# A change to a kernel

A Trainium2 kernel in raw Bass. Each change is traced through the code before it is run; then its result is given, and at the end why.

## The inputs

From the reference program:

~~~python
kernel_name = 'mk_conv_preact_d4_conv_nhwc128_r2_569a6b'
~~~

The reference program's inputs, by name, type and shape:

~~~text
x: float32 [1, 256, 256, 64]
L0_conv_mask: float32 [1, 256, 256]
L0_conv_norm_g: float32 [64]
L0_conv_norm_b: float32 [64]
L0_conv_Wl: float32 [64, 64]
L0_conv_Wr: float32 [64, 64]
L0_conv_Wlg: float32 [64, 64]
L0_conv_Wrg: float32 [64, 64]
L0_conv_Wog: float32 [64, 64]
L0_conv_out_norm_g: float32 [64]
L0_conv_out_norm_b: float32 [64]
L0_conv_Wout: float32 [64, 64]
L1_conv_mask: float32 [1, 256, 256]
L1_conv_norm_w: float32 [64]
L1_conv_norm_b: float32 [64]
L1_conv_w_left: float32 [64, 64]
L1_conv_w_right: float32 [64, 64]
L1_conv_w_lgate: float32 [64, 64]
L1_conv_w_rgate: float32 [64, 64]
L1_conv_w_ogate: float32 [64, 64]
L1_conv_onorm_w: float32 [64]
L1_conv_onorm_b: float32 [64]
L1_conv_w_out: float32 [64, 64]
L2_conv_Wa1: float32 [64, 16]
L2_conv_ba1: float32 [16]
L2_conv_Wa2: float32 [64, 16]
L2_conv_ba2: float32 [16]
L2_conv_Wb1: float32 [64, 16]
L2_conv_bb1: float32 [16]
L2_conv_Wb2: float32 [64, 16]
L2_conv_bb2: float32 [16]
L2_conv_ln2_g: float32 [16]
L2_conv_ln2_b: float32 [16]
L2_conv_Wg: float32 [64, 64]
L2_conv_bg: float32 [64]
L2_conv_Wz: float32 [16, 64]
L2_conv_bz: float32 [64]
L3_conv_ln_in_w: float32 [64]
L3_conv_ln_in_b: float32 [64]
L3_conv_Wga: float32 [64, 64]
L3_conv_bga: float32 [64]
L3_conv_Wla: float32 [64, 64]
L3_conv_bla: float32 [64]
L3_conv_Wgb: float32 [64, 64]
L3_conv_bgb: float32 [64]
L3_conv_Wlb: float32 [64, 64]
L3_conv_blb: float32 [64]
L3_conv_ln_o_w: float32 [64]
L3_conv_ln_o_b: float32 [64]
L3_conv_Wgo: float32 [64, 64]
L3_conv_bgo: float32 [64]
L3_conv_Wlo: float32 [64, 64]
L3_conv_blo: float32 [64]
~~~

## The kernel

This version passes the check below. Parts that the changes do not touch are left out, as marked.

~~~python
from contextlib import ExitStack
import numpy as np
import concourse.bass as bass
from concourse import mybir
F32 = mybir.dt.float32
BF16 = mybir.dt.bfloat16
F16 = mybir.dt.float16
ALU = mybir.AluOpType
ACT = mybir.ActivationFunctionType
AXIS = mybir.AxisListType
P = 128
S = 256
C = 64
HALF = S // 2
CH = 512
NCH = HALF * S // CH
ROWS = CH // S
SEG = 16
SCH = SEG // ROWS
BODY = 2 * SCH
BATCH = 8
R_PART, R_ONE = 32, 96
EPS = 1e-5
FIRST = 16
LN_SET = "natural_log_exp_and_others"
V_LN_G, V_LN_B, V_ON_G, V_ON_B, V_GATE_B, V_OUT_B, NVEC = range(7)
class Counter:
    def __init__(self, handle, base):
        self.sem, self.base = handle, base
    def __call__(self, n):
        return n + self.base
    def advance(self, n):
        self.base += n
def build(nc, a, out):
    with ExitStack() as ctx:
        def sb(name, shape, dt=F32):
            return ctx.enter_context(nc.sbuf_tensor(name, shape, dt))
        def counter(name, base=FIRST):
            return Counter(ctx.enter_context(nc.semaphore(name)), base)
# ... lines 40 to 48 left out
        ps = [ctx.enter_context(nc.psum_tensor(f"ps{n}", [P, 2, 512], F32)) for n in range(4)]
        c = {n: counter(n) for n in (
            "fold_vec", "fold_mm", "fold_act", "stat_done", "z_done", "sq_done", "var_done", "log_done", "r_done", "r_part", "r_split", "spread_done",
            "xn_done", "hi_done", "lo_done", "proj_done", "gate_mm_done", "sig_done", "gate_done", "masked", "lr_done", "pair_read",
            "tr_done", "tr_copied", "tri_done", "packed", "o_copied", "o_stored", "o_moved",
            "ln_stat", "ln_root", "ln_scale", "centered", "scaled", "wt_done", "wt_copied", "gated",
            "out_mm_done", "u_cleared", "out_gated", "x_new", "counted", "aggregated")}
        for n, ring in (("const_in", 1), ("x_in", 8), ("lr_out", 2), ("gate_out", 4), ("lr_in", 2),
# ... lines 57 to 66 left out
def start_counters(nc, c, k, a):
    with nc.Block() as block:
        @block.sync
        def _(sp):
            for name, counter in c.items():
                sp.sem_inc(counter.sem, counter.base)
def first_statistics(nc, a, c, k):
# ... lines 74 to 76 left out
    with ExitStack() as ctx:
        xin = ctx.enter_context(nc.sbuf_tensor("xin", [P, 4, wide], F32))
        block = ctx.enter_context(nc.Block())
        @block.sync
        def _(sp):
            with sp.Fori(0, turns // 4) as t:
                for s in range(4):
                    sp.wait_ge(c["stat_done"].sem, c["stat_done"](t * 4 + s - 3))
                    sp.dma_start(xin[:, s, :], x[:, bass.ds((t * 4 + s) * wide, wide)]).then_inc(c[f"xc_in{s}"].sem, 16)
            for name in lasting:
                sp.dma_start(k[name][:], a[name]).then_inc(c["const_in0"].sem, 16)
            sp.wait_ge(c["const_in0"].sem, c["const_in0"](16 * len(lasting)))
        @block.vector
        def _(dve):
            with dve.Fori(0, turns // 4) as t:
                for s in range(4):
                    load = c[f"xc_in{s}"]
                    dve.wait_ge(load.sem, load(t * 16 + 16))
                    for q in range(4):
                        last = dve.bn_stats(k["gn_stats"][:, bass.ds(t * 16 + s * 4 + q, 1), :].rearrange("p a b -> p (a b)"),
                                            xin[:, s, q * CH:(q + 1) * CH])
                    last.then_inc(c["stat_done"].sem, 1)
# ... lines 99 to 102 left out
def layer(nc, n, kind, a, x, x_new, c, k, ps):
# ... lines 104 to 106 left out
    H = 16 if kind == "plain" else C
    HG = 16 if low == BF16 else 8
    left_right = a[f"left_right{n}"]
    with ExitStack() as ctx:
        shapes = ({"w_heads": ([P, 2, S], F16), "w_gate": ([P, 2, P], F16), "largest": ([P, 3], F32), "spread": ([P, BATCH, P], BF16)}
                  if normed_in else {"w_proj": ([P, 640], F32)})
        w = {**k, **{name: ctx.enter_context(nc.sbuf_tensor(f"{name}{n}", *shape)) for name, shape in shapes.items()}}
# ... lines 114 to 120 left out
                def _(pe):
                    fold.multiply_statistics(pe)
                    fold.multiply_bias(pe)
                    fold.center_output(pe)
                block.scalar(fold.root)
                @block.vector
                def _(dve):
                    fold.scale_and_shift(dve)
                    fold.scale_output(dve)
                    fold.take_output(dve)
                    fold.plain_weights(dve)
            fold.finish()
            project_plain(nc, n, HG, x, a["gate"], left_right, c, w, ps)
    with ExitStack() as ctx:
        O = ctx.enter_context(nc.sbuf_tensor(f"O{n}", [P, 2, HALF, 2, H], F32))
        triangle(nc, n, not masked, low, H, HG, left_right, O, c, k, ps)
        output(nc, n, masked, H, O, x, a["gate"], x_new, c, k, ps)
class Fold:
    def __init__(self, nc, ctx, n, kind, a, c, k, ps):
# ... lines 140 to 146 left out
        self.k = k = {**k, **{name: ctx.enter_context(nc.sbuf_tensor(f"{name}_{n}", shape, F32)) for name, shape in shapes}}
# ... lines 148 to 160 left out
        order = (["mean", "var"] + (["shift"] if self.normed_in else []) + ["bias"] + ([] if self.normed_in else ["plain_bias"])
                 + ([] if self.masked else ["centered"]) + (["weights", "sizes", "largest"] if self.normed_in else []))
        self.mm_of = {name: at + 1 for at, name in enumerate(order)}
        self.first = 8 if self.normed_in else 6
# ... lines 165 to 170 left out
    def load(self, sp):
        for dst, src in self.loads:
            sp.dma_start(dst, src).then_inc(self.loaded.sem, 16)
    def counted(self, ins):
        self.mm_count += 1
        ins.then_inc(self.mm.sem, 1)
    def step(self, dve, ins):
        self.steps += 1
        ins.then_inc(self.done.sem, 1)
        dve.wait_ge(self.done.sem, self.done(self.steps))
    def multiply_statistics(self, pe):
        k = self.k
        pe.wait_ge(self.done.sem, self.done(1))
        self.counted(pe.matmul(self.P_MEAN[:, 0:1], k["pool_w"][:], self.mean, start=True, stop=True))
        pe.wait_ge(self.done.sem, self.done(4))
        self.counted(pe.matmul(self.P_VAR[:, 0:1], k["pool_w"][:], self.power, start=True, stop=True))
        if self.normed_in:
            pe.wait_ge(self.done.sem, self.done(6))
            self.counted(pe.matmul(self.P_SHIFT[:, 0:1], k["basis"][:], self.shift, start=True, stop=True))
# ... lines 190 to 203 left out
    def multiply_weights(self, pe):
        k = self.k
        pe.wait_ge(self.done.sem, self.done(self.weights_scaled))
        for lo, hi, bank in ((0, 512, self.P_PROJ), (512, 640, self.P_GATE)):
            w = hi - lo
            pe.matmul(bank[:, 0:w], k["basis"][:], k["w_scaled"][:, lo:hi], start=True, stop=False)
            pe.matmul(bank[:, 0:w], k["ln_sel"][:], k["w_raw"][:, lo:hi], start=False, stop=False)
            last = pe.matmul(bank[:, 0:w], k["last_row"][:], k["b_rows"][:, lo:hi], start=False, stop=True)
        self.counted(last)
    def turn_sizes(self, pe):
        pe.wait_ge(self.done.sem, self.done(self.sized))
        self.counted(pe.transpose(self.P_SIZE[0:3, :], self.k["size"][:], self.k["ident"][:]))
    def spread_sizes(self, pe):
        pe.wait_ge(self.done.sem, self.done(self.on_diagonal))
        self.counted(pe.matmul(self.P_LARGEST, self.k["ones3"][:], self.k["size_diag"][:], start=True, stop=True))
    def center_output(self, pe):
        if not self.masked:
            pe.wait_ge(self.done.sem, self.done(self.out_scaled))
            self.counted(pe.matmul(self.P_CENTER, self.k["h_center"][:], self.k["w_out"][:], start=True, stop=True))
    def root(self, act):
        act.wait_ge(self.mm.sem, self.mm(self.mm_of["var"]))
        act.activation(self.std, self.P_VAR[:, 0:1], ACT.Sqrt, bias=self.k["unit"][:, 2:3]).then_inc(self.rooted.sem, 1)
    def scale_and_shift(self, dve):
# ... lines 227 to 232 left out
        step(dve, dve.tensor_copy(self.group_mean, self.P_MEAN[:, 0:1]))
        step(dve, dve.tensor_tensor(self.off, self.mean, self.group_mean, ALU.subtract))
        step(dve, dve.scalar_tensor_tensor(self.power, self.off, self.off, self.var, ALU.mult, ALU.add))
        dve.wait_ge(self.rooted.sem, self.rooted(1))
        step(dve, dve.reciprocal(self.scale, self.std))
        step(dve, dve.scalar_tensor_tensor(self.shift, self.group_mean, -1.0, self.scale, ALU.mult, ALU.mult))
    def plain_weights(self, dve):
        k, step, mm = self.k, self.step, self.mm
        step(dve, dve.tensor_copy(k["w_proj"][:], k["w_raw"][:]))
        dve.wait_ge(mm.sem, mm(self.mm_of["plain_bias"]))
        step(dve, dve.tensor_copy(k["mask"][:].rearrange("p g b i -> p (g b i)"), self.P_PROJ))
    def centering(self, dve):
        k, step, mm = self.k, self.step, self.mm
        step(dve, dve.tensor_scalar(k["center"][:], k["basis"][:], self.scale, None, ALU.mult))
        dve.wait_ge(mm.sem, mm(self.mm_of["shift"]))
        step(dve, dve.tensor_tensor(k["shift"][:], self.P_SHIFT[:, 0:1], k["unit"][:, 0:1], ALU.add))
    def normed_weights(self, dve, beside):
        k, mm, vec = self.k, self.mm, self.k["vec"]
        def step(ins):
            self.step(dve, ins)
# ... lines 253 to 277 left out
        for w, halves in ((k["w_both"][:].rearrange("p a e -> p (a e)"), k["w_heads"]), (folded[:, CH:640], k["w_gate"])):
            step(dve.tensor_copy(halves[:, 0, :], w))
            step(dve.tensor_tensor(halves[:, 1, :], w, halves[:, 0, :], ALU.subtract))
        step(dve.tensor_copy(k["spread"][:].rearrange("p a b -> p (a b)"), k["spread_in"]))
    def scale_output(self, dve):
        k, step, mm, vec = self.k, self.step, self.mm, self.k["vec"]
        assert self.steps == self.first
        dve.wait_ge(self.loaded.sem, self.loaded(16 * len(self.loads)))
        if not self.masked:
            dve.wait_ge(mm.sem, mm(self.mm_of["bias"]))
            step(dve, dve.tensor_tensor(k["out_bias"][:], self.P_BIAS, vec[:, V_OUT_B:V_OUT_B + 1], ALU.add))
            step(dve, dve.tensor_scalar(k["w_out"][:], k["w_out"][:], vec[:, V_ON_G:V_ON_G + 1], None, ALU.mult))
    def take_output(self, dve):
        k, mm = self.k, self.mm
        if self.masked:
            dve.wait_ge(mm.sem, mm(self.mm_of["bias"]))
            self.step(dve, dve.tensor_copy(k["mask"][:].rearrange("p g b i -> p b g i"), self.P_TURN.rearrange("p (b g i) -> p b g i", b=2, g=2)))
        else:
            dve.wait_ge(mm.sem, mm(self.mm_of["centered"]))
            self.step(dve, dve.tensor_copy(k["w_out"][:], self.P_CENTER))
    def finish(self):
        assert self.steps == self.all_steps
        self.loaded.advance(16 * len(self.loads))
        self.mm.advance(self.mm_count)
        self.rooted.advance(1)
        self.done.advance(self.steps)
SEG_PARTS = 8
def store_part(sp, left_right, stage, seg, HG, part, done):
    lr, kb, g = part // 4, part // 2 % 2, part % 2
    groups = left_right[lr].rearrange("n k b s e -> k n b s e")
    src = stage[:, g, kb, lr, :, :]
    dst = groups[:, :, kb, bass.ds(seg + g * (S // SEG // 2), 1), :].rearrange("k n s e -> k n (s e)")
    sp.dma_start(dst, src).then_inc(done.sem, 16)
def project(nc, n, kind, low, HG, x, a, left_right, c, k, ps):
    LOAD, CENTER, VARIANCE, SPLIT, NORM = 16, 14, 13, 5, 4
    masked, gate = kind != "normed", a["gate"]
    with ExitStack() as ctx:
        def sb(name, shape, dt=F32):
            return ctx.enter_context(nc.sbuf_tensor(f"{name}_{n}", shape, dt))
        xs, zs, sq = sb("xs", [P, 8, CH]), sb("zs", [P, 16, CH]), sb("sq", [P, 2, CH])
        log_var, r, r_rest, r_mid = (sb(name, [2 * BATCH, CH], dt) for name, dt in
                                     (("log_var", F32), ("r", F32), ("r_rest", F32), ("r_mid", BF16)))
        r_terms = sb("r_terms", [P, 2, CH], BF16)
        xn, hi, lo = sb("xn", [P, 2, CH]), sb("hi", [P, 8, CH], F16), sb("lo", [P, 8, CH], F16)
        sig, gates = sb("sig", [P, 4, CH]), sb("gates", [P, 4, CH])
        paired = low == BF16
        stage = sb("stage", [P, 2, 2, 2, 2, C // HG, SEG * HG], low)
        Z, VAR, R, GATE = ps[0][:, 0, :], ps[0][0:2 * BATCH, 1, :], ps[1][:, 0, :], ps[1][:, 1, :]
        PAIR = [ps[2], ps[3]]
        AHEAD_Z = [Z, GATE]
        pair_read = c["pair_read"] if masked else c["lr_done"]
        fold = Fold(nc, ctx, n, kind, a, c, {**k, "spread_in": xn[:].rearrange("p a b -> p (a b)")}, ps)
        block = ctx.enter_context(nc.Block())
        bodies = NCH // BODY
        def pair(row, a):
            return PAIR[row].rearrange("p g (b a e) -> p (g b) a e", b=2, a=2)[:, :, a, :]
        def staged(b, q, row):
            at = q % SCH * ROWS + row
            return stage[:, b].rearrange("p g b l n (h i) -> p (g b) (l n) h i", h=HG)[:, :, :, :, at]
        def bodies_of(eng, step):
            with eng.Fori(0, bodies - 1) as i:
                for q in range(BODY):
                    step(i, q, lambda lead: True)
            for q in range(BODY):
                step(bodies - 1, q, lambda lead: q + lead < BODY)
        @block.sync
        def _(sp):
            def load(i, q):
                m = i * BODY + q
                sp.wait_ge(c["z_done"].sem, c["z_done"](m - 6))
                sp.dma_start(xs[:, q % 8:q % 8 + 2, :].rearrange("p a b -> p (a b)"),
                             x[:, bass.ds(m * CH, 2 * CH)]).then_inc(c[f"x_in{q % 8 // 2}"].sem, 16)
            def store_gate(i, q):
                m = i * BODY + q
                sp.wait_ge(c["gate_done"].sem, c["gate_done"](m + 2))
                sp.dma_start(gate[:, bass.ds(m * CH, 2 * CH)],
                             gates[:, q % 4:q % 4 + 2, :].rearrange("p a b -> p (a b)")).then_inc(c[f"gate_out{q % 4 // 2}"].sem, 16)
            def store_parts(i, q):
                if q % SCH < SEG_PARTS // 2:
                    seg = q // SCH - 1
                    if q % SCH == 0:
                        sp.wait_ge(c["lr_done"].sem, c["lr_done"]((i * BODY + q) * 2))
                    for part in (q % SCH * 2, q % SCH * 2 + 1):
                        store_part(sp, left_right, stage[:, seg % 2], i * 2 + seg, HG, part, c[f"lr_out{seg % 2}"])
            def step(i, q, more, first=False):
                if q % 2 == 0 and more(LOAD):
                    load(i, q + LOAD)
                if not (first and q < SCH):
                    store_parts(i, q)
                if q % 2 == 1:
                    store_gate(i, q - 1)
            load(0, 0)
            fold.load(sp)
            for q in range(2, LOAD, 2):
                load(0, q)
            for q in range(BODY):
                step(0, q, lambda lead: True, first=True)
            with sp.Fori(1, bodies - 1) as i:
                for q in range(BODY):
                    step(i, q, lambda lead: True)
            for q in range(BODY):
                step(bodies - 1, q, lambda lead: q + lead < BODY)
            for q in range(SEG_PARTS // 2):
                store_parts(bodies, q)
            for s in range(2):
                sp.wait_ge(c[f"gate_out{s}"].sem, c[f"gate_out{s}"](16 * NCH // 4))
            for s in range(2):
                sp.wait_ge(c[f"lr_out{s}"].sem, c[f"lr_out{s}"](16 * SEG_PARTS * bodies))
        @block.tensor
        def _(pe):
            def center(i, q, bank, readers):
                m = i * BODY + q
                load = c[f"x_in{q % 8 // 2}"]
                pe.wait_ge(load.sem, load(i * 32 + (q // 8 + 1) * 16))
                pe.wait_ge(c["sq_done"].sem, c["sq_done"](readers))
                pe.matmul(bank, k["center"][:], xs[:, q % 8, :], start=True, stop=True).then_inc(c["z_done"].sem, 1)
            def variance(i, q):
                m = i * BODY + q
                pe.wait_ge(c["sq_done"].sem, c["sq_done"](m + 1))
                at = q % BATCH
                if at == 0:
                    batch = i * (BODY // BATCH) + q // BATCH
                    pe.wait_ge(c["log_done"].sem, c["log_done"](batch))
                w = k["var_w"][:, 2 * (BATCH - 1 - at):2 * (2 * BATCH - 1 - at)]
                pe.matmul(VAR, w, sq[:, q % 2, :], start=(at == 0), stop=(at == BATCH - 1)).then_inc(c["var_done"].sem, 1)
            def spread(i, q):
                m = i * BODY + q
                b = q // BATCH
                pe.wait_ge(c["r_split"].sem, c["r_split"](i * (BODY // BATCH) + b + 1))
                pe.wait_ge(c["xn_done"].sem, c["xn_done"](m))
                pe.matmul(R, k["spread"][:, q % BATCH, :], r_terms[:, b % 2, :], start=True, stop=True).then_inc(c["spread_done"].sem, 1)
            def heads(i, q, row):
                m = i * BODY + q
                if row == 0:
                    pe.wait_ge(c["lo_done"].sem, c["lo_done"](m + 1))
                pe.wait_ge(pair_read.sem, pair_read(m * 2 + row - 1))
                for kb in range(2):
                    at = row * S + kb * P
                    for step, (tokens, part) in enumerate(((hi, 0), (lo, 0), (hi, 1))):
                        for g in range(2):
                            half = slice(g * C, g * C + C)
                            last = pe.matmul(PAIR[row][:, g, kb * S:kb * S + S], tokens[half, q % 8, at:at + P],
                                             k["w_heads"][half, part, :], start=(step == 0), stop=(step == 2))
                last.then_inc(c["proj_done"].sem, 1)
            def out_gate(i, q):
                m = i * BODY + q
                pe.wait_ge(c["gate_done"].sem, c["gate_done"](m))
                pe.matmul(GATE, k["w_gate"][:, 0, :], hi[:, q % 8, :], start=True, stop=False)
                pe.matmul(GATE, k["w_gate"][:, 0, :], lo[:, q % 8, :], start=False, stop=False)
                pe.matmul(GATE, k["w_gate"][:, 1, :], hi[:, q % 8, :], start=False, stop=True).then_inc(c["gate_mm_done"].sem, 1)
            def step(i, q, more):
                if more(NORM):
                    spread(i, q + NORM)
                if more(CENTER):
                    center(i, q + CENTER, Z, i * BODY + q + CENTER)
                heads(i, q, 0)
                heads(i, q, 1)
                out_gate(i, q)
                if more(VARIANCE):
                    variance(i, q + VARIANCE)
            fold.multiply_statistics(pe)
            pe.wait_ge(fold.done.sem, fold.done(8))
            between = {0: (fold.multiply_bias, fold.center_output), 1: (fold.multiply_weights,), 4: (fold.turn_sizes,),
                       5: (fold.spread_sizes,)}
            for q in range(CENTER):
                center(0, q, AHEAD_Z[q % 2], q - 1)
                if q > 0:
                    variance(0, q - 1)
                for part in between.get(q, ()):
                    part(pe)
                if q >= CENTER - NORM:
                    spread(0, q - (CENTER - NORM))
            pe.wait_ge(fold.done.sem, fold.done(fold.all_steps))
            bodies_of(pe, step)
        @block.scalar
        def _(act):
            def square(i, q, bank):
                m = i * BODY + q
                act.wait_ge(c["z_done"].sem, c["z_done"](m + 1))
                act.wait_ge(c["xn_done"].sem, c["xn_done"](m - 15))
                act.activation(zs[:, q % 16, :], bank, ACT.Identity, bias=k["shift"][:])
                act.wait_ge(c["var_done"].sem, c["var_done"](m - 1))
                act.activation(sq[:, q % 2, :], bank, ACT.Square, bias=k["shift"][:]).then_inc(c["sq_done"].sem, 1)
            def root(i, b):
                batch = i * (BODY // BATCH) + b
                act.preload_act_table_set(LN_SET)
                act.wait_ge(c["var_done"].sem, c["var_done"](batch * BATCH + BATCH))
                act.activation(log_var[:], VAR, ACT.Ln, bias=k["unit"][0:2 * BATCH, 2:3]).then_inc(c["log_done"].sem, 1)
                act.wait_ge(c["log_done"].sem, c["log_done"](batch + 1))
                act.wait_ge(c["r_split"].sem, c["r_split"](batch))
                act.activation(r[:], log_var[:], ACT.Exp, scale=-0.5).then_inc(c["r_done"].sem, 1)
            def gate_pair(i, q, row):
                m = i * BODY + q
                slot = (2 * q + row) % 4
                act.wait_ge(c["proj_done"].sem, c["proj_done"](m * 2 + row + 1))
                act.wait_ge(c["lr_done"].sem, c["lr_done"](m * 2 + row - 3))
                act.activation(sig[:, slot, :].rearrange("p (c e) -> p c e", c=4), pair(row, 0),
                               ACT.Sigmoid, scale=k["largest"][:, 0:1]).then_inc(c["sig_done"].sem, 1)
            def root_step(i, q, more):
                if more(VARIANCE) and (q + VARIANCE) % BATCH == BATCH - 1:
                    root(i, (q + VARIANCE) // BATCH)
            def step(i, q, more):
                m = i * BODY + q
                if more(CENTER):
                    square(i, q + CENTER, Z)
                gate_pair(i, q, 0)
                gate_pair(i, q, 1)
                root_step(i, q, more)
                act.wait_ge(c["gate_mm_done"].sem, c["gate_mm_done"](m + 1))
                stored = c[f"gate_out{q % 4 // 2}"]
                act.wait_ge(stored.sem, stored(i * 64 + q // 4 * 16))
                act.activation(gates[:, q % 4, :], GATE, ACT.Sigmoid, scale=k["largest"][:, 2:3]).then_inc(c["gate_done"].sem, 1)
            fold.root(act)
            act.wait_ge(fold.done.sem, fold.done(8))
            for q in range(CENTER):
                square(0, q, AHEAD_Z[q % 2])
                if q == BATCH:
                    root(0, 0)
            start = (2 * BATCH - 1 - VARIANCE) % BATCH + 1
            for q in range(start):
                step(0, q, lambda lead: True)
            with act.Fori(0, bodies - 2) as i:
                for q in range(start, start + BODY):
                    step(i, q, lambda lead: True)
            for q in range(start, 2 * BODY):
                step(bodies - 2, q, lambda lead: q + lead < 2 * BODY)
        @block.vector
        def _(dve):
            def split_r(i, b):
                batch = i * (BODY // BATCH) + b
                parts, split = c["r_part"], c["r_split"]
                terms = [r_terms[R_PART * part:R_PART * part + 2 * BATCH, b % 2, :] for part in range(3)]
                dve.wait_ge(c["r_done"].sem, c["r_done"](batch + 1))
                dve.wait_ge(c["spread_done"].sem, c["spread_done"](batch * BATCH - BATCH))
                dve.tensor_copy(terms[0], r[:]).then_inc(parts.sem, 1)
                dve.wait_ge(parts.sem, parts(batch * 3 + 1))
                dve.tensor_tensor(r_rest[:], r[:], terms[0], ALU.subtract).then_inc(parts.sem, 1)
                dve.wait_ge(parts.sem, parts(batch * 3 + 2))
                dve.tensor_copy(r_mid[:], r_rest[:]).then_inc(parts.sem, 1)
                dve.wait_ge(parts.sem, parts(batch * 3 + 3))
                dve.tensor_copy(terms[1], r_mid[:])
                dve.tensor_tensor(terms[2], r_rest[:], r_mid[:], ALU.subtract).then_inc(split.sem, 1)
                dve.wait_ge(split.sem, split(batch + 1))
            def clear_r_terms():
                dve.memset(r_terms[:], 0.0).then_inc(c["r_part"].sem, 1)
                dve.wait_ge(c["r_part"].sem, c["r_part"](1))
                dve.memset(r_terms[R_ONE:R_ONE + 1, :, :], 1.0).then_inc(c["r_part"].sem, 1)
                c["r_part"].advance(2)
            def norm(i, q):
                m = i * BODY + q
                dve.wait_ge(c["spread_done"].sem, c["spread_done"](m + 1))
                dve.wait_ge(c["lo_done"].sem, c["lo_done"](m - 1))
                if masked:
                    dve.wait_ge(c["gate_mm_done"].sem, c["gate_mm_done"](m - 7))
                    dve.tensor_tensor(hi[:, q % 8, :], zs[:, q % 16, :], R, ALU.mult).then_inc(c["hi_done"].sem, 1)
                dve.tensor_tensor(xn[:, q % 2, :], zs[:, q % 16, :], R, ALU.mult).then_inc(c["xn_done"].sem, 1)
                dve.wait_ge(c["xn_done"].sem, c["xn_done"](m + 1))
                if not masked:
                    dve.wait_ge(c["gate_mm_done"].sem, c["gate_mm_done"](m - 7))
                    dve.tensor_copy(hi[:, q % 8, :], xn[:, q % 2, :]).then_inc(c["hi_done"].sem, 1)
                dve.wait_ge(c["hi_done"].sem, c["hi_done"](m + 1))
                dve.tensor_tensor(lo[:, q % 8, :], xn[:, q % 2, :], hi[:, q % 8, :], ALU.subtract).then_inc(c["lo_done"].sem, 1)
            def left_and_right(i, q):
                m = i * BODY + q
                b = q // SCH
                if q % SCH == 0 and not masked:
                    dve.wait_ge(c[f"lr_out{b}"].sem, c[f"lr_out{b}"](i * 16 * SEG_PARTS))
                for row in range(ROWS):
                    factor = sig[:, (2 * q + row) % 4, :].rearrange("p (c n h) -> p c n h", c=4, h=HG)
                    dst = factor if masked else staged(b, q, row)
                    dve.wait_ge(c["sig_done"].sem, c["sig_done"](m * 2 + row + 1))
                    dve.scalar_tensor_tensor(dst, pair(row, 1).rearrange("p c (n h) -> p c n h", h=HG),
                                             k["largest"][:, 1:2], factor, ALU.mult, ALU.mult).then_inc(pair_read.sem, 1)
            def step(i, q, more):
                if more(NORM):
                    norm(i, q + NORM)
                if more(SPLIT) and (q + SPLIT) % BATCH == 0:
                    split_r(i, (q + SPLIT) // BATCH)
                left_and_right(i, q)
            fold.scale_and_shift(dve)
            fold.centering(dve)
            fold.scale_output(dve)
            fold.normed_weights(dve, beside=clear_r_terms)
            split_r(0, 0)
            for q in range(NORM):
                norm(0, q)
            bodies_of(dve, step)
        if masked:
            @block.gpsimd
            def _(pool):
                def mask_pair(i, q, row):
                    m = i * BODY + q
                    b = q // SCH
                    if q % SCH == 0 and row == 0:
                        pool.wait_ge(c[f"lr_out{b}"].sem, c[f"lr_out{b}"](i * 16 * SEG_PARTS))
                    pool.wait_ge(c["pair_read"].sem, c["pair_read"](m * 2 + row + 1))
                    product = sig[:, (2 * q + row) % 4, :].rearrange("p (a n h) -> p a n h", a=4, h=HG)
                    by_g = k["mask"][:].rearrange("p g b i -> p (g b) i")
                    mk = by_g[:, :, bass.ds(m * ROWS + row, 1)].unsqueeze(3).to_broadcast([P, 4, P // HG, HG])
                    pool.tensor_tensor(staged(b, q, row), product, mk,
                                       ALU.mult).then_inc(c["lr_done"].sem, 1)
# ... lines 579 to 606 left out
    c["r_part"].advance(3 * batches)
    for name in ("z_done", "sq_done", "var_done", "spread_done", "xn_done", "hi_done", "lo_done", "gate_mm_done", "gate_done"):
        c[name].advance(NCH)
    for name in ("proj_done", "sig_done", "lr_done") + (("pair_read",) if masked else ()):
        c[name].advance(2 * NCH)
def project_plain(nc, n, HG, x, gate, left_right, c, k, ps):
    with ExitStack() as ctx:
        def sb(name, shape, dt=F32):
            return ctx.enter_context(nc.sbuf_tensor(f"{name}_{n}", shape, dt))
# ... lines 616 to 618 left out
        TILES, GATE = [ps[0][:, q, :] for q in range(2)], [ps[1][:, q, :] for q in range(2)]
# ... lines 620 to 623 left out
            def load(i, q):
                m = i * BODY + q
                sp.wait_ge(c["xn_done"].sem, c["xn_done"](m - 7))
                sp.dma_start(xs[:, q % 8, :], x[:, bass.ds(m * CH, CH)]).then_inc(c[f"x_in{q % 8}"].sem, 16)
            def store(i, q):
                m = i * BODY + q
                sp.wait_ge(c["gate_done"].sem, c["gate_done"](m + 1))
                sp.dma_start(gate[:, bass.ds(m * CH, CH)], gates[:, q % 4, :]).then_inc(c[f"gate_out{q % 4}"].sem, 16)
                if q % SCH == SCH - 1:
                    sp.wait_ge(c["lr_done"].sem, c["lr_done"](m + 1))
                    b = q // SCH
                    for part in range(SEG_PARTS):
                        store_part(sp, left_right, stage[:, b], i * 2 + b, HG, part, c[f"lr_out{b}"])
# ... lines 637 to 666 left out
            def affine(i, q):
                m = i * BODY + q
                load = c[f"x_in{q % 8}"]
                dve.wait_ge(load.sem, load(i * 32 + (q // 8 + 1) * 16))
                dve.wait_ge(c["gate_mm_done"].sem, c["gate_mm_done"](m - 3))
                dve.tensor_scalar(xn[:, q % 4, :], xs[:, q % 8, :], k["gn"][:, 6:7], k["gn"][:, 7:8],
                                  ALU.mult, ALU.add).then_inc(c["xn_done"].sem, 1)
            def multiply(i, q):
                m = i * BODY + q
                dve.wait_ge(c["proj_done"].sem, c["proj_done"](m + 1))
                dve.wait_ge(c["sig_done"].sem, c["sig_done"](m - 1))
                dve.tensor_tensor(biased[:, q % 2].rearrange("p a b -> p (a b)"), TILES[q % 2],
                                  k["mask"][:].rearrange("p g b i -> p (g b i)"), ALU.add).then_inc(c["masked"].sem, 1)
                dve.wait_ge(c["masked"].sem, c["masked"](m + 1))
                dve.wait_ge(c["lr_done"].sem, c["lr_done"](m - 1))
                dve.tensor_tensor(product[:, q % 2], biased[:, q % 2, :, 0:C], biased[:, q % 2, :, C:P],
                                  ALU.mult).then_inc(c["sig_done"].sem, 1)
# ... lines 684 to 722 left out
def triangle(nc, n, turned, low, H, HG, left_right, O, c, k, ps):
    turns = H // HG // 2
    rounded_first = low == BF16
    RING = 2 if turned else 4
    with ExitStack() as ctx:
        left = ctx.enter_context(nc.sbuf_tensor(f"left{n}", [P, 2, 2, S // SEG, HG * SEG], low))
        right = ctx.enter_context(nc.sbuf_tensor(f"right{n}", [P, 2, 2, S // SEG, HG * SEG], low))
        packed = ctx.enter_context(nc.sbuf_tensor(f"packed{n}", [P, RING, 2, S], low))
        rounded = ctx.enter_context(nc.sbuf_tensor(f"rounded{n}", [P, 4, 2 * S], BF16)) if rounded_first else None
        right_t = ctx.enter_context(nc.sbuf_tensor(f"right_t{n}", [P, 2, 2, S], F32)) if turned else None
        block = ctx.enter_context(nc.Block())
        def channel(t, s, h):
            return t * (2 * HG) + (s * HG + h)
        def rows_of(block, s, h):
            return block[:, s].rearrange("p b s (h i) -> p b s h i", h=HG)[:, :, :, h, :]
        def rounded_of(slot):
            return rounded[:, slot].rearrange("p (b g i) -> p b g i", b=2, g=2)
        def o_of(ch):
            return O[:].rearrange("p b i g h -> p b g i h")[:, :, :, :, bass.ds(ch, 1)].rearrange("p b g i h -> p b g (i h)")
        @block.sync
        def _(sp):
            with sp.Fori(0, turns) as t:
                for s in range(2):
                    sp.wait_ge(c["tri_done"].sem, c["tri_done"](channel(t, s, 0) - HG))
                    for lr, dst in ((0, left), (1, right)):
                        sp.dma_start(dst[:, s].rearrange("p b s e -> p (b s e)"),
                                     left_right[lr, bass.ds(t * 2 + s, 1)].rearrange("n k b s e -> k (n b s e)")
                                     ).then_inc(c[f"lr_in{s}"].sem, 16)
        @block.tensor
        def _(pe):
            def turn(t, s, h):
                ch = channel(t, s, h)
                pe.wait_ge(c["packed"].sem, c["packed"](ch + 1))
                pe.wait_ge(c["tr_copied"].sem, c["tr_copied"](ch - 1))
                for kb in range(2):
                    for jb in range(2):
                        at = kb * S + jb * P
                        last = pe.transpose(ps[2 + h % 2][:, 0, at:at + P],
                                            packed[:, h % RING, jb, kb * P:kb * P + P], k["ident"][:])
                last.then_inc(c["tr_done"].sem, 1)
# ... lines 763 to 789 left out
            def pack(t, s, h):
                ch = channel(t, s, h)
                if h == 0:
                    load = c[f"lr_in{s}"]
                    dve.wait_ge(load.sem, load(t * 32 + 32))
                free = c["tr_done"] if turned else c["tri_done"]
                dve.wait_ge(free.sem, free(ch + 1 - RING))
                dve.tensor_copy(packed[:, h % RING].rearrange("p b (s i) -> p b s i", i=SEG),
                                rows_of(right, s, h)).then_inc(c["packed"].sem, 1)
            def turned_copy(t, s, h):
                ch = channel(t, s, h)
                dve.wait_ge(c["tr_done"].sem, c["tr_done"](ch + 1))
                dve.wait_ge(c["tri_done"].sem, c["tri_done"](ch - 1))
                dve.tensor_copy(right_t[:, h % 2].rearrange("p b j -> p (b j)"),
                                ps[2 + h % 2][:, 0, :]).then_inc(c["tr_copied"].sem, 1)
            def spread_out(ch):
                dve.wait_ge(c["o_copied"].sem, c["o_copied"](ch + 1))
                dve.tensor_copy(o_of(ch), rounded_of(ch % 4)).then_inc(c["o_stored"].sem, 1)
# ... lines 808 to 827 left out
            def _(pool):
                with pool.Fori(0, turns) as t:
                    for s in range(2):
                        for h in range(0, HG, 2):
                            ch = channel(t, s, h)
                            pool.wait_ge(c["o_copied"].sem, c["o_copied"](ch + 1))
                            pool.tensor_copy(o_of(ch), rounded_of(h % 4)).then_inc(c["o_moved"].sem, 1)
# ... lines 835 to 854 left out
def output(nc, n, gate_first, H, O, x, gate, x_new, c, k, ps):
    counted = n < 3
    HH = 2 * H
    BATCHES = 2 if gate_first else 4
    BATCH = BODY // BATCHES
    TOK = 2 * ROWS * BATCH
    STAT, CENTER, SCALE, TURN, GATED, OUTMM, OUTGATED = BATCH + 6, 5, 4, 3, 2, 1 if gate_first else 2, 1
    LOAD_X, LOAD_G = 4, 6 if gate_first else 5
    RING = 4
    with ExitStack() as ctx:
        def sb(name, shape, dt=F32):
            return ctx.enter_context(nc.sbuf_tensor(f"out_{name}_{n}", shape, dt))
        xs, gs, xo = sb("xs", [P, RING, CH]), sb("gs", [P, RING, CH]), sb("xo", [P, RING, CH])
        centered = sb("centered", [P, RING, 2, 4, H]) if gate_first else None
        scaled = sb("scaled", [P, RING, 2, 4, H])
        if gate_first:
            u = sb("u", [P, RING, CH])
        else:
            u, og = sb("u", [P, RING, CH]), sb("og", [P, RING, CH])
        bn = sb("bn", [P, BATCHES, 2, TOK, 3])
        std, rs = sb("std", [P, BATCHES, 2 * TOK]), sb("rs", [P, BATCHES, 2, TOK])
        TURNED, OUT = [ps[q // 2][0:HH, q % 2, :] for q in range(4)], [ps[2 + q // 2][:, q % 2, :] for q in range(4)]
        block = ctx.enter_context(nc.Block())
        bodies = NCH // BODY
        rows = O[:].rearrange("p b i g h -> p b (i g) h")
        def per_token(values, q):
            at = q % BATCH * 2 * ROWS
            return values[:, q // BATCH % BATCHES, :, at:at + 2 * ROWS, :].to_broadcast([P, 2, 2 * ROWS, H])
        def bodies_of(eng, step):
            with eng.Fori(0, bodies - 1) as i:
                for q in range(BODY):
                    step(i, q, lambda lead: True)
            for q in range(BODY):
                step(bodies - 1, q, lambda lead: q + lead < BODY)
        @block.sync
        def _(sp):
            def load_x(i, q):
                m = i * BODY + q
                free = c["out_mm_done"] if gate_first else c["x_new"]
                sp.wait_ge(free.sem, free(m - 3))
                sp.dma_start(xs[:, q % RING, :], x[:, bass.ds(m * CH, CH)]).then_inc(c[f"xc_in{q % RING}"].sem, 16)
            def load_g(i, q):
                m = i * BODY + q
                free = c["gated"] if gate_first else c["out_gated"]
                sp.wait_ge(free.sem, free(m - 3))
                sp.dma_start(gs[:, q % RING, :], gate[:, bass.ds(m * CH, CH)]).then_inc(c[f"gc_in{q % RING}"].sem, 16)
            def step(i, q, more):
                if more(LOAD_G):
                    load_g(i, q + LOAD_G)
                if more(LOAD_X):
                    load_x(i, q + LOAD_X)
                m = i * BODY + q
                sp.wait_ge(c["x_new"].sem, c["x_new"](m + 1))
                sp.dma_start(x_new[:, bass.ds(m * CH, CH)], xo[:, q % RING, :]).then_inc(c[f"x_out{q % RING}"].sem, 16)
            for q in range(4):
                load_g(0, q)
                load_x(0, q)
            for q in range(4, LOAD_G):
                load_g(0, q)
            bodies_of(sp, step)
            for s in range(RING):
                sp.wait_ge(c[f"x_out{s}"].sem, c[f"x_out{s}"](16 * NCH // RING))
        @block.vector
        def _(dve):
            def statistics(i, q):
                m = i * BODY + q
                b = q // BATCH % BATCHES
                if gate_first:
                    dve.wait_ge(c["centered"].sem, c["centered"](m - 15))
                for jb in range(2):
                    for row in range(ROWS):
                        at = (q % BATCH * ROWS + row) * 2
                        tokens = rows[:, jb, bass.ds(i * (BODY * 2 * ROWS) + (q * ROWS + row) * 2, 2), :]
                        last = dve.bn_stats(bn[:, b, jb, at:at + 2, :].rearrange("p g s -> p (g s)"), tokens.rearrange("p g h -> p h g"))
                last.then_inc(c["ln_stat"].sem, 1)
            def invert(i, b):
                batch = i * BATCHES + b
                dve.wait_ge(c["ln_root"].sem, c["ln_root"](batch + 1))
                dve.wait_ge(c["scaled"].sem, c["scaled"](batch * BATCH - (BATCHES - 1) * BATCH))
                dve.reciprocal(rs[:, b % BATCHES].rearrange("p b t -> p (b t)"), std[:, b % BATCHES]).then_inc(c["ln_scale"].sem, 1)
                dve.wait_ge(c["ln_scale"].sem, c["ln_scale"](batch + 1))
            def gate_input(i, q):
                m = i * BODY + q
                dve.wait_ge(c["wt_copied"].sem, c["wt_copied"](m + 1))
                load = c[f"gc_in{q % RING}"]
                dve.wait_ge(load.sem, load(i * 64 + (q // RING + 1) * 16))
                dve.wait_ge(c["out_mm_done"].sem, c["out_mm_done"](m - 3))
                dve.tensor_tensor(u[:, q % RING], TURNED[q % 4], gs[:, q % RING, :], ALU.mult).then_inc(c["gated"].sem, 1)
            def gate_output(i, q):
                m = i * BODY + q
                dve.wait_ge(c["out_mm_done"].sem, c["out_mm_done"](m + 1))
                load = c[f"gc_in{q % RING}"]
                dve.wait_ge(load.sem, load(i * 64 + (q // RING + 1) * 16))
                dve.wait_ge(c["x_new"].sem, c["x_new"](m - 3))
                dve.scalar_tensor_tensor(og[:, q % RING], OUT[q % 4], k["out_bias"][:], gs[:, q % RING, :],
                                         ALU.add, ALU.mult).then_inc(c["out_gated"].sem, 1)
            def count(i, q):
                m = i * BODY + q
                dve.wait_ge(c["x_new"].sem, c["x_new"](m + 1))
                dve.bn_stats(k["gn_stats"][:, bass.ds(m, 1), :].rearrange("p a b -> p (a b)"), xo[:, q % RING, :]).then_inc(c["counted"].sem, 1)
            def aggregate():
                old_mean, var, sums = k["gn"][:, 0:1], k["gn"][:, 1:2], k["gn"][:, 8:10]
                mean, off = k["gn"][:, 10:11], k["gn"][:, 11:12]
                done = c["aggregated"]
                dve.wait_ge(c["counted"].sem, c["counted"](NCH))
                dve.tensor_reduce(sums, k["gn_sums"][:], AXIS.X, ALU.add).then_inc(done.sem, 1)
                dve.wait_ge(done.sem, done(1))
                dve.tensor_scalar(mean, sums[:, 0:1], 1.0 / (NCH * CH), None, ALU.mult).then_inc(done.sem, 1)
                dve.wait_ge(done.sem, done(2))
                dve.tensor_tensor(off, mean, old_mean, ALU.subtract).then_inc(done.sem, 1)
                dve.wait_ge(done.sem, done(3))
                dve.tensor_tensor(off, off, off, ALU.mult).then_inc(done.sem, 1)
                dve.wait_ge(done.sem, done(4))
                dve.scalar_tensor_tensor(var, sums[:, 1:2], 1.0 / (NCH * CH), off, ALU.mult, ALU.subtract).then_inc(done.sem, 1)
                dve.wait_ge(done.sem, done(5))
            def step(i, q, more):
                if more(STAT):
                    statistics(i, q + STAT)
                if more(CENTER) and (q + CENTER) % BATCH == 0:
                    invert(i, (q + CENTER) // BATCH)
                if gate_first and more(GATED):
                    gate_input(i, q + GATED)
                if not gate_first and more(OUTGATED):
                    gate_output(i, q + OUTGATED)
                if counted and not gate_first:
                    count(i, q)
            if HH < P:
                dve.memset(u[:], 0.0).then_inc(c["u_cleared"].sem, 1)
            for q in range(BATCH):
                statistics(0, q)
            for q in range(STAT - BATCH):
                statistics(0, q + BATCH)
                if q == 0:
                    invert(0, 0)
            for b in range(1, (CENTER - 1) // BATCH + 1):
                invert(0, b)
            if gate_first:
                for q in range(GATED):
                    gate_input(0, q)
            if not gate_first:
                for q in range(OUTGATED):
                    gate_output(0, q)
            bodies_of(dve, step)
            if gate_first:
                aggregate()
        @block.gpsimd
        def _(pool):
            def center(i, q):
                m = i * BODY + q
                pool.wait_ge(c["ln_stat"].sem, c["ln_stat"](m + 1))
                pool.wait_ge(c["scaled"].sem, c["scaled"](m - 3))
                pool.tensor_tensor(centered[:, q % RING], rows[:, :, bass.ds(m * 2 * ROWS, 2 * ROWS), :], per_token(bn[:, :, :, :, 1:2], q),
                                   ALU.subtract).then_inc(c["centered"].sem, 1)
            def scale(i, q):
                m = i * BODY + q
                if q % BATCH == 0:
                    batch = i * BATCHES + q // BATCH
                    pool.wait_ge(c["ln_scale"].sem, c["ln_scale"](batch + 1))
                pool.wait_ge(c["wt_done"].sem, c["wt_done"](m - 3))
                if gate_first:
                    pool.wait_ge(c["centered"].sem, c["centered"](m + 1))
                    tokens = centered[:, q % RING]
                else:
                    tokens = rows[:, :, bass.ds(m * 2 * ROWS, 2 * ROWS), :]
                pool.tensor_tensor(scaled[:, q % RING], tokens, per_token(rs[:].unsqueeze(4), q),
                                   ALU.mult).then_inc(c["scaled"].sem, 1)
            def add_residual(i, q):
                m = i * BODY + q
                pool.wait_ge(c["out_gated"].sem, c["out_gated"](m + 1))
                load, stored = c[f"xc_in{q % RING}"], c[f"x_out{q % RING}"]
                pool.wait_ge(load.sem, load(i * 64 + (q // RING + 1) * 16))
                pool.wait_ge(stored.sem, stored(i * 64 + q // RING * 16))
                if counted:
                    pool.wait_ge(c["counted"].sem, c["counted"](m - 3))
                pool.tensor_tensor(xo[:, q % RING, :], og[:, q % RING], xs[:, q % RING, :], ALU.add).then_inc(c["x_new"].sem, 1)
            def step(i, q, more):
                if gate_first and more(CENTER):
                    center(i, q + CENTER)
                if not gate_first and more(SCALE):
                    scale(i, q + SCALE)
                if gate_first:
                    if more(SCALE):
                        scale(i, q + SCALE)
                else:
                    add_residual(i, q)
            if gate_first:
                for q in range(CENTER):
                    center(0, q)
                    if q >= CENTER - SCALE:
                        scale(0, q - (CENTER - SCALE))
            else:
                for q in range(SCALE):
                    scale(0, q)
            bodies_of(pool, step)
        @block.tensor
        def _(pe):
            def turn(i, q):
                m = i * BODY + q
                pe.wait_ge(c["scaled"].sem, c["scaled"](m + 1))
                free = c["gated"] if gate_first else c["wt_copied"]
                pe.wait_ge(free.sem, free(m - 3))
                for row in range(ROWS):
                    for jb in range(2):
                        at = row * S + jb * P
                        last = pe.transpose(TURNED[q % 4][:, at:at + P],
                                            scaled[:, q % RING, jb, 2 * row:2 * row + 2, :].rearrange("p g h -> p (g h)"), k["ident"][:])
                last.then_inc(c["wt_done"].sem, 1)
            def multiply(i, q):
                m = i * BODY + q
                ready = c["gated"] if gate_first else c["wt_copied"]
                pe.wait_ge(ready.sem, ready(m + 1))
                bank_free = c["counted"] if gate_first else c["out_gated"]
                pe.wait_ge(bank_free.sem, bank_free(m - 3))
                if gate_first:
                    pe.matmul(OUT[q % 4], k["w_out"][:], u[:, q % RING], start=True, stop=False)
                    load = c[f"xc_in{q % RING}"]
                    pe.wait_ge(load.sem, load(i * 64 + (q // RING + 1) * 16))
                    mm = pe.matmul(OUT[q % 4], k["ident"][:], xs[:, q % RING, :], start=False, stop=True)
                else:
                    mm = pe.matmul(OUT[q % 4], k["w_out"][:], u[:, q % RING], start=True, stop=True)
                mm.then_inc(c["out_mm_done"].sem, 1)
            def step(i, q, more):
                if more(TURN):
                    turn(i, q + TURN)
                if more(OUTMM):
                    multiply(i, q + OUTMM)
            for q in range(TURN):
                turn(0, q)
            for q in range(OUTMM):
                multiply(0, q)
            bodies_of(pe, step)
        @block.scalar
        def _(act):
            def copy(i, q):
                m = i * BODY + q
                act.wait_ge(c["wt_done"].sem, c["wt_done"](m + 1))
                if gate_first:
                    ins = act.activation(TURNED[q % 4], TURNED[q % 4], ACT.Identity, scale=k["vec"][:, V_ON_G:V_ON_G + 1],
                                         bias=k["vec"][:, V_ON_B:V_ON_B + 1])
                else:
                    act.wait_ge(c["out_mm_done"].sem, c["out_mm_done"](m - 3))
                    ins = act.activation(u[0:HH, q % RING], TURNED[q % 4], ACT.Copy)
                ins.then_inc(c["wt_copied"].sem, 1)
            def root(i, b):
                batch = i * BATCHES + b
                act.wait_ge(c["ln_stat"].sem, c["ln_stat"](batch * BATCH + BATCH))
                act.wait_ge(c["ln_scale"].sem, c["ln_scale"](batch - BATCHES + 1))
                squares = bn[:, b % BATCHES, :, :, 2:3].rearrange("p b t s -> p (b t) s")
                act.activation(std[:, b % BATCHES, :].unsqueeze(2), squares, ACT.Sqrt, scale=1.0 / H,
                               bias=k["unit"][:, 2:3]).then_inc(c["ln_root"].sem, 1)
            def step(i, q, more):
                if more(TURN):
                    copy(i, q + TURN)
                if gate_first:
                    m = i * BODY + q
                    act.wait_ge(c["out_mm_done"].sem, c["out_mm_done"](m + 1))
                    stored = c[f"x_out{q % RING}"]
                    act.wait_ge(stored.sem, stored(i * 64 + q // RING * 16))
                    act.activation(xo[:, q % RING, :], OUT[q % 4], ACT.Copy,
                                   accum_out=k["gn_sums"][:, 0, bass.ds(m, 1)]).then_inc(c["x_new"].sem, 1)
                    act.activation(OUT[q % 4], OUT[q % 4], ACT.Square, scale=-1.0, bias=k["gn"][:, 0:1],
                                   accum_out=k["gn_sums"][:, 1, bass.ds(m, 1)]).then_inc(c["counted"].sem, 1)
                if more(STAT) and (q + STAT) % BATCH == BATCH - 1:
                    root(i, (q + STAT) // BATCH)
            for b in range(STAT // BATCH):
                root(0, b)
            if HH < P:
                act.wait_ge(c["u_cleared"].sem, c["u_cleared"](1))
            for q in range(TURN):
                copy(0, q)
            bodies_of(act, step)
    for s in range(RING):
        for name in ("xc_in", "gc_in", "x_out"):
            c[f"{name}{s}"].advance(16 * NCH // RING)
    if HH < P:
        c["u_cleared"].advance(1)
    batches = NCH // BATCH
    for name in ("ln_root", "ln_scale"):
        c[name].advance(batches)
    if gate_first:
        c["aggregated"].advance(5)
    for name in ("ln_stat", "scaled", "wt_done", "wt_copied", "out_mm_done", "x_new",
                 *(("centered", "gated") if gate_first else ("out_gated",))) + (("counted",) if counted else ()):
        c[name].advance(NCH)
def constants():
    basis = np.zeros((C, C), np.float32)
    for m in range(C - 1):
        basis[:m + 1, m] = 1 / np.sqrt((m + 1) * (m + 2))
        basis[m + 1, m] = -(m + 1) / np.sqrt((m + 1) * (m + 2))
    live = (np.arange(P) % C != C - 1)
    group = np.arange(P) % C // 2
    var_w = np.zeros((P, 4 * BATCH - 2), np.float32)
    spread = np.zeros((P, BATCH, P), np.float32)
# ... lines 1148 to 1168 left out
def twice(w):
    out = np.zeros((2, w.shape[0], 2, w.shape[1]), np.float32)
    for g in range(2):
        out[g, :, g, :] = w
    return out.reshape(2 * w.shape[0], 2 * w.shape[1])
def layouts(inputs):
# ... lines 1175 to 1179 left out
    def vectors(**by_column):
        out = np.zeros((P, NVEC), np.float32)
        for name, w in by_column.items():
            w = np.concatenate([w, w])
            out[:len(w), columns[name]] = w
        return out
    def add(n, gates, projections, out_gate, w_out, vec, gate_bias=None, proj_bias=None, out_gate_bias=None):
        w = [twice(np.concatenate(part, axis=1)) for part in (gates, projections)] + [twice(out_gate)]
        arrays[f"w_proj{n}"] = np.concatenate(w, axis=1)
        rows = np.zeros((2, 640), np.float32)
        if gate_bias is not None:
            for at, bias in ((0, np.concatenate(gate_bias)), (256, np.concatenate(proj_bias)), (512, out_gate_bias)):
                for g in range(2):
                    rows[g, at + g * len(bias):at + (g + 1) * len(bias)] = bias
        arrays[f"b_rows{n}"] = rows
        arrays[f"w_out{n}"] = twice(w_out)
        arrays[f"vec{n}"] = vec
# ... lines 1197 to 1223 left out
def scratch(nc):
    out = {}
    for name in ("x_dram0", "x_dram1", "gate"):
        out[name] = nc.dram_tensor(name, [P, HALF * S], F32, kind="Internal").ap()
    for n, (groups, per, dt) in enumerate(((8, 8, F32), (4, 16, BF16), (2, 8, F32), (8, 8, F32))):
        out[f"left_right{n}"] = nc.dram_tensor(f"left_right{n}", [2, groups, P, 2, S // SEG, per * SEG], dt, kind="Internal").ap()
    return out
def kernel(**inputs):
    import concourse.bacc as bacc
    from concourse.bass_utils import run_bass_kernel_spmd
    nc = bacc.Bacc("TRN2", target_bir_lowering=False, num_devices=1)
    arrays = layouts(inputs)
    a = {name: nc.dram_tensor(f"in_{name}", list(v.shape), F32, kind="ExternalInput").ap() for name, v in arrays.items()}
    a.update(scratch(nc))
    out = nc.dram_tensor("out", [P, HALF * S], F32, kind="ExternalOutput").ap()
    build(nc, a, out)
    r = run_bass_kernel_spmd(nc, [{f"in_{name}": v for name, v in arrays.items()}], core_ids=[0])
    y = np.asarray(r.results[0]["out"])
    return y.reshape(2, C, HALF * S).transpose(0, 2, 1).reshape(1, S, S, C)
~~~

## The check

Each version is built for the chip and then run in the instruction-level simulator with its race detector on. The run must end, and the outputs must be finite and agree with the reference within bounds. A version can fail by a data race, a semaphore race, a deadlock, NaN or inf, wrong values, a read of memory that it has not written, or a refusal by the build. The simulator fills memory that was never written with NaN and refuses most reads of bytes that still belong to an earlier tile. The race detector takes semaphore waits and drains, with what follows from them, as order. Queue order serves between TensorE's matmuls and transposes, except in the row-tile case below; on another engine it does not order a compute instruction's write after an earlier compute instruction's read, whatever the distance. It also counts as data races, when nothing orders them, two engines on one PSUM bank and 32-partition quadrant, reads included; two matmuls from different row tiles of one tiling mode into one bank and quadrant; and two Pool instructions in which different Q7 cores both read or both write the same 16 partitions, the cores being counted from each operand's start partition. A wait on an engine's compute instruction covers its earlier compute instructions. Most reads of SBUF or PSUM bytes last written under another tensor's name are refused, padding included.

## Change 1, to the kernel above

~~~diff
--- before.py
+++ after.py
@@ -1004,7 +1004,7 @@
                 pool.wait_ge(c["ln_stat"].sem, c["ln_stat"](m + 1))
                 pool.wait_ge(c["scaled"].sem, c["scaled"](m - 3))
                 pool.tensor_tensor(centered[:, q % RING], rows[:, :, bass.ds(m * 2 * ROWS, 2 * ROWS), :], per_token(bn[:, :, :, :, 1:2], q),
-                                   ALU.subtract).then_inc(c["centered"].sem, 1)
+                                   ALU.pow).then_inc(c["centered"].sem, 1)
             def scale(i, q):
                 m = i * BODY + q
                 if q % BATCH == 0:
~~~

### Trace

1. The diff has one hunk, in `output`, Pool block, function `center`. It alters the ALU operation of one `pool.tensor_tensor` from `ALU.subtract` to `ALU.pow`. Output `centered[:, q % RING]`, first input `rows[...]` (a view of `O`), second input `per_token(bn[:, :, :, :, 1:2], q)` and the increment on `c["centered"]` keep their places. No shape, slot, bank, semaphore or wait changes.

2. Is the ordering disturbed? `center` for m waits on `ln_stat(m + 1)`, raised by the last `bn_stats` of `statistics` for m, and on `scaled(m - 3)`. For m = 0 the second wait is already met at the base of 16. For m = 4, slot 0 is reused, and `scaled(1)` says that `scale(0)` has read slot 0. A middle trip m = 20 waits for `scaled(17)`, so slot 0's reader m = 16 is done. At the last m, NCH = 128 * 256 / 512 = 64, so m = 63 waits for `scaled(60)`, whose reader m = 59 used slot 3. The counts match those of a single increment per m, which the operation does not alter. Races and deadlock are closed by these lines.

3. Are the operands legal for Pool? `centered`, `O` and `bn` are all made by `nc.sbuf_tensor`, F32, so no PSUM operand is involved. The output is [P, 2, 4, H], and `per_token` broadcasts to [P, 2, 2 * ROWS, H] = [P, 2, 4, H]. The shapes agree. Is `pow` an operation that Pool takes in a two-tensor form? The Trainium skill does not say. No printed line or rule refuses it, so a build refusal remains a possibility and cannot be derived.

4. Are the bytes written before the read? `bn[..., 1:2]` is a field of the three per group that `bn_stats` writes, two tokens per call, at `at:at + 2`. The sole difference is how the values combine. The second field is used as a token's mean (the third goes to `squares` with `scale=1.0 / H`, a sum of squares about the mean). Nothing unwritten is read.

5. What values enter? The original computed `O - mean`, a layer-norm centering over H channels. The new expression is O raised to mean. `O` holds triangle results: sums of products of left and right factors. Each factor comes from a projection times a sigmoid, by `scalar_tensor_tensor(dst, pair(row, 1)..., factor, ALU.mult, ALU.mult)`; the projection part `pair(row, 1)` is a matmul result with no clamp or absolute value. The sigmoid is positive, so the sign of the factor is that of the projection, and sums of products of these take both signs. The mask multiplies only and removes no sign in general.

6. What does pow give there? The exponent is the mean over H channels, an ordinary fp32 fraction. A negative fp32 base with a non-integer exponent has no real result, so the elementwise power is NaN. With H channels per token and 4 tokens by 2 halves by 128 partitions in the first call alone, negative bases occur in the first call at m = 0. A zero base with a negative mean would give inf; with mean 0 it gives 1.

7. Could the NaN be lost later? `scale` writes `scaled` as `centered` times `rs`; NaN stays. The PE transposes it into `TURNED`. ScalarE applies Identity with scale and bias in place. `gate_input` multiplies by `gs` into `u`. `multiply` runs `pe.matmul(OUT[q % 4], k["w_out"][:], u[:, q % RING], start=True, stop=False)`, which spreads a NaN over the output rows of that column, since NaN times any weight, zero included, is NaN. The residual adds to it, and `xo` takes it by Copy and is stored to `x_new`. `accum_out` carries it into `gn_sums`, and `aggregate` into `k["gn"]`.

8. Is the branch reached? `center` runs when `gate_first` is true, the `masked` argument passed in `layer`. The line that sets `masked` there is left out. The kernel builds masked machinery (`mask_pair`, `centered`, `aggregate`) and one BF16 `left_right1` beside F32 ones, so at least one masked layer is consistent with the printed code.

9. Weighing: ordering, shapes and writes are unchanged. The certain fault is numerical: negative bases to fractional powers give NaN in the first `center` call, before any value comparison. Finite but wrong values would need a pow that hides signs, and a build refusal rests on an unprinted rule. The forecast is NaN on the way.

Verdict before the run: it produces NaN or inf (chance of passing: 2 in 100).

### Result

The version produced NaN or inf.

~~~text
NonfiniteError: out_centered_0 has 33041 nan elements, 50.41656494140625%
~~~

## Why change 1 failed

Another version passed the same check. Against the failing version:

~~~diff
--- before.py
+++ after.py
@@ -428,11 +428,13 @@
             def step(i, q, more):
                 if more(NORM):
                     spread(i, q + NORM)
+                heads(i, q, 0)
+                heads(i, q, 1)
+                if more(CENTER):
+                    pe.wait_ge(c["sq_done"].sem, c["sq_done"](i * BODY + q + CENTER))
+                out_gate(i, q)
                 if more(CENTER):
                     center(i, q + CENTER, Z, i * BODY + q + CENTER)
-                heads(i, q, 0)
-                heads(i, q, 1)
-                out_gate(i, q)
                 if more(VARIANCE):
                     variance(i, q + VARIANCE)
             fold.multiply_statistics(pe)
@@ -1004,7 +1006,7 @@
                 pool.wait_ge(c["ln_stat"].sem, c["ln_stat"](m + 1))
                 pool.wait_ge(c["scaled"].sem, c["scaled"](m - 3))
                 pool.tensor_tensor(centered[:, q % RING], rows[:, :, bass.ds(m * 2 * ROWS, 2 * ROWS), :], per_token(bn[:, :, :, :, 1:2], q),
-                                   ALU.pow).then_inc(c["centered"].sem, 1)
+                                   ALU.subtract).then_inc(c["centered"].sem, 1)
             def scale(i, q):
                 m = i * BODY + q
                 if q % BATCH == 0:
~~~

`center` computes `centered = rows op per_token(bn[:, :, :, :, 1:2], q)`. The failing version gives `ALU.pow` where the passing one gives `ALU.subtract`, so a token's value is raised to a fractional mean instead of being centred by it. `rows` views `O`, signed sums of products. A negative base with a non-integer exponent has no real power.

The message fits one call: a slot of `centered` with H = 64 holds 128 * 2 * 4 * 64 = 65536 elements, and 33041 / 65536 = 50.4166 %, the printed share. About half of the values being negative is the likely reading. The name `out_centered_0` places it in layer 0, before PE or the residual is involved.

The second hunk, `ALU.pow` back to `ALU.subtract`, removes the cause: a cure, not a silencing. The waits on `ln_stat` and `scaled` are the same in both versions.

The deciding rule is arithmetic on the code's lines, and the message counts its effect. A chip would be harmed too: by the code the layer norm is no longer centred, whatever a chip's pow returns for a negative base (not run).

The trace in hindsight. The forecast was right. Step 6 decided it: negative bases under a fractional exponent, "in the first call at m = 0", and the count of 65536 elements equals one call's slot. Step 3's open doubt is settled: the build accepted pow on Pool. Step 8 leaned on the left-out line that sets `masked`; since `centered` exists only `if gate_first`, the name `out_centered_0` settles that layer 0 takes that branch. Step 5's "sign of the factor is that of the projection" also rests on the sign of `k["largest"][:, 1:2]`, set in left-out lines; mixed signs follow either way. Step 7's path to `gn_sums` was not needed, as the message names `centered` itself.

To carry over. When an edit changes only the ALU operation, check the sign and range of both operands against the new operation's domain: pow over signed data with a fractional exponent yields NaN, though every wait and shape still holds.
